# A change to a kernel

A Trainium2 kernel in raw Bass. Each change is traced through the code before it is run; then its result is given, and at the end why.

## The inputs

From the reference program:

~~~python
kernel_name = 'mk_adaln_ffn_d1_seqx_r4_145234'
_drawn_inputs = setup_inputs
def setup_inputs(seed: int=0):
    np.random.seed(seed)
    _w = jnp.asarray
    def _rec_inputs():
        import jax
        import jax.numpy as jnp
        _rk = jax.random.key(seed)
        x = -7.109e-05 + 0.9999 * jax.random.normal(jax.random.fold_in(_rk, 1), (128, 64, 1024), jnp.float32)
        _lenS = 64 - jax.random.randint(jax.random.fold_in(_rk, 7), (128,), 0, max(1, 64 // 4) + 1, jnp.int32)
        _lenS2 = 64 - jax.random.randint(jax.random.fold_in(_rk, 8), (128,), 0, max(1, 64 // 4) + 1, jnp.int32)
        itok_B_0_15 = jax.random.randint(jax.random.fold_in(_rk, 11), (128,), 0, 16, jnp.int32)
        return (x, itok_B_0_15)
    x, itok_B_0_15 = _rec_inputs()
    def _L0_cond_setup():
        import jax, jax.numpy as jnp
        import numpy as np
        NUM_CONDITIONS = 16
        IN_CH = 64
        OUT_CH = 64
        B = 64
        T = 1024
        key = jax.random.key(seed)
        k_x, k_w, k_c = jax.random.split(key, 3)
        x = jax.random.normal(k_x, (B, IN_CH, T), dtype=jnp.float32)
        bound = float(np.sqrt(6.0 / IN_CH))
        weights = jax.random.uniform(k_w, (NUM_CONDITIONS, IN_CH, OUT_CH), dtype=jnp.float32, minval=-bound, maxval=bound)
        condition = jax.random.randint(k_c, (B,), 0, NUM_CONDITIONS, dtype=jnp.int64)
        return {'x': x, 'weights': weights, 'condition': condition}
    _L0_cond_all = _L0_cond_setup()
    _L0_cond_in = {k: v for k, v in _L0_cond_all.items() if k in ('weights',)}
    del _L0_cond_all
    def _L0_ffn_setup():
        import jax, jax.numpy as jnp
        import numpy as np
        C_CLAMP = 0.5
        EPS = 1e-06
        key = jax.random.key(seed)
        ks = jax.random.split(key, 6)
        B_, S, D, O, R, E = (4, 512, 1024, 1024, 16, 8)
        x = jax.random.normal(ks[0], (B_, S, D), dtype=jnp.float32)
        W = jax.random.normal(ks[1], (O, D), dtype=jnp.float32) * (1.0 / np.sqrt(D))
        b = jax.random.normal(ks[2], (O,), dtype=jnp.float32) * 0.01
        A = jax.random.normal(ks[3], (E, D, R), dtype=jnp.float32) * (1.0 / np.sqrt(D))
        Bm = jax.random.normal(ks[4], (E, R, O), dtype=jnp.float32) * (1.0 / np.sqrt(R))
        p_scores = jax.random.uniform(ks[5], (E,), dtype=jnp.float32)
        return {'x': x, 'W': W, 'b': b, 'A': A, 'B': Bm, 'p_scores': p_scores}
    _L0_ffn_all = _L0_ffn_setup()
    _L0_ffn_in = {k: v for k, v in _L0_ffn_all.items() if k in ('W', 'b', 'A', 'B', 'p_scores')}
    del _L0_ffn_all
    return {'x': x, 'itok_B_0_15': itok_B_0_15, 'L0_cond_weights': _L0_cond_in['weights'], 'L0_ffn_W': _L0_ffn_in['W'], 'L0_ffn_b': _L0_ffn_in['b'], 'L0_ffn_A': _L0_ffn_in['A'], 'L0_ffn_B': _L0_ffn_in['B'], 'L0_ffn_p_scores': _L0_ffn_in['p_scores']}
def setup_inputs(seed=0):
    import zlib
    import numpy as np
    out = dict(_drawn_inputs(seed))
    spreads = {}
    factors = {'L0_ffn_b': 8.0}
    for name, (base, spread) in spreads.items():
        noise = np.random.default_rng([zlib.crc32(name.encode()), seed]).standard_normal(out[name].shape)
        drawn = base * np.exp(spread * noise) if base else spread * noise
        out[name] = jnp.asarray(drawn.astype(out[name].dtype))
    for name, factor in factors.items():
        out[name] = (out[name] * factor).astype(out[name].dtype)
    return out
~~~

## The kernel

This version passes the check below. Parts that the changes do not touch are left out, as marked.

~~~python
import concourse.bass as bass
from concourse import mybir
from contextlib import ExitStack
def conditioned_clamped_low_rank_linear_kernel(
    nc: bass.Bass,
    x: bass.AP,
    condition: bass.AP,
    cond_w: bass.AP,
    w: bass.AP,
    b: bass.AP,
    a: bass.AP,
    bm: bass.AP,
    p_scores: bass.AP,
    out: bass.AP,
):
    fp32 = mybir.dt.float32
    fp32r = mybir.dt.float32r
    bf16 = mybir.dt.bfloat16
    i32 = mybir.dt.int32
    ALU = mybir.AluOpType
    ACT = mybir.ActivationFunctionType
    B, C, D = x.shape
    E = cond_w.shape[1]
    _, X, R = a.shape
    P = 128
    PER = P // C
    TILES = B // PER
    PAIRS = TILES // 2
    KC = D // P
    HC = KC // 2
    H = D // 2
    XR = X * R
    WARM = 8
    STEPS = PAIRS // 2
    CLAMP, EPS = 0.5, 1e-6
    W11, W21, W22, T1, T2, T3, T4 = range(7)
    W12 = T4
    W_ORDER = (W11, W12, W21, W22)
    T_ORDER = (T4, T2, T1, T3)
    S1, S2, S3, S4 = range(4)
    S_ORDER = (S2, S3, S1, S4)
# ... lines 42 to 47 left out
    with ctx:
        def sb(name, shape, dt):
            return ctx.enter_context(nc.sbuf_tensor(name, shape, dt))
        def pb(name, shape):
            return ctx.enter_context(nc.psum_tensor(name, shape, fp32))
        def sem(name):
            return ctx.enter_context(nc.semaphore(name))
        with ExitStack() as loaded:
            w_hi_raw, w_lo_raw = (loaded.enter_context(nc.sbuf_tensor(name, [P, 7, HC, H], fp32))
                                  for name in ("w_hi_raw", "w_lo_raw"))
            a_lo_raw = loaded.enter_context(nc.sbuf_tensor("a_lo_raw", [P, KC, XR], fp32))
            b_lo_raw = loaded.enter_context(nc.sbuf_tensor("b_lo_raw", [P, D], fp32))
            u_raw = loaded.enter_context(nc.sbuf_tensor("u_raw", [P, 2 * P], fp32))
# ... lines 61 to 64 left out
        u_lo = sb("u_lo", [P, 2 * P], fp32r)
        a_hi = sb("a_hi", [P, KC, XR], fp32r)
        b_hi = sb("b_hi", [P, D], fp32r)
        bias = sb("bias", [P, 3, H], fp32)
        mixer = sb("mixer", [P, 2, P], fp32)
        x_in = sb("x_in", [P, 4, D], fp32)
        y = sb("y", [P, KC, 2, 2 * P], fp32r)
        s_hi = sb("s_hi", [P, 4, HC, P], fp32r)
        s_lo = sb("s_lo", [P, 4, HC, P], fp32r)
        s14 = sb("s14", [P, 2, HC, P], fp32)
        s23 = sb("s23", [P, 2, HC, P], fp32)
        u_hi = sb("u_hi", [P, 2 * P], fp32r)
        z0 = sb("z0", [P, 2, D], fp32)
        z1 = sb("z1", [P, D], fp32)
        squares = sb("squares", [P, D], bf16)
        cond_ids = sb("cond_ids", [1, B], i32)
        stats = sb("stats", [P, 24], fp32)
        half = stats[:, 0:1]
        p_col = stats[:, 1:2]
        table_out = stats[:, 2:3]
        z11_sq, z12_sq = stats[:, 3:4], stats[:, 4:5]
        def stat(n, r):
            return stats[:, 6 + 2 * n + r:7 + 2 * n + r]
        Z_SQ, M_SQ, NORM_Z, NORM_M, TWICE_M, HALF_OVER_M, GAMMA = range(7)
        y_hi, y_lo = y[:, :, 0, :], y[:, :, 1, :]
        lo, up_ = slice(0, H), slice(H, D)
        idle = squares[:, lo]
        raw11 = w_hi_raw[:, T1, :, :]
        raw12 = w_lo_raw[:, T1, :, :]
        raw21 = w_hi_raw[:, T3, :, :]
        raw22 = w_lo_raw[:, T2, :, :]
        raw = {W11: raw11, W12: raw12, W21: raw21, W22: raw22}
        raw_t = {T1: raw12, T2: raw22, T3: w_lo_raw[:, T3, :, :], T4: raw21}
        a_raw = a_lo_raw[:, :, :]
        b_raw = b_lo_raw[:, :]
        mix_ps = pb("mix_ps", [P, 2, H])
        a_ps = pb("a_ps", [P, H])
        b_ps = pb("b_ps", [P, H])
        c_ps = pb("c_ps", [P, H])
        m_ps = pb("m_ps", [P, D])
        u_ps = pb("u_ps", [P, H])
        m_last_ps = mix_ps[:, :, :].rearrange("p h n -> p (h n)")
        x_loaded = [sem(f"x_loaded{s}") for s in range(4)]
        mixer_loaded = [sem(f"mixer_loaded{r}") for r in range(2)]
        out0_stored = sem("out0_stored")
        out1_stored = sem("out1_stored")
        w_loaded = {n: [sem(f"w{name}_{k}_loaded") for k in range(HC)]
                    for n, name in ((W11, "11"), (W12, "12"), (W21, "21"), (W22, "22"))}
# ... lines 113 to 146 left out
        p_done = [None] + [sem(f"p{n}_done") for n in range(1, 8)]
        p1_biased = sem("p1_biased")
        p4_biased = sem("p4_biased")
# ... lines 150 to 152 left out
        z12_ready = sem("z12_ready")
        z21_ready = sem("z21_ready")
        z22_ready = sem("z22_ready")
        z11_squared = sem("z11_squared")
        z12_squared = sem("z12_squared")
        z1_squared = sem("z1_squared")
        m_squared = [sem(f"m{r}_squared") for r in range(2)]
        z0_sum_ready = sem("z0_sum_ready")
        norm_z_ready = [sem(f"norm_z{r}_ready") for r in range(2)]
        norm_m_ready = [sem(f"norm_m{r}_ready") for r in range(2)]
        residual0_ready = sem("residual0_ready")
        residual1_ready = sem("residual1_ready")
        u_done = sem("u_done")
        u_copied = sem("u_copied")
        u_summed = sem("u_summed")
        u_hi_ready = sem("u_hi_ready")
        u_lo_ready = sem("u_lo_ready")
        m_done = [sem(f"m{r}_done") for r in range(2)]
        twice_m_ready = [sem(f"twice_m{r}_ready") for r in range(2)]
        over_m_ready = [sem(f"over_m{r}_ready") for r in range(2)]
        gamma_ready = [sem(f"gamma{r}_ready") for r in range(2)]
        out0_ready = sem("out0_ready")
        out1_ready = sem("out1_ready")
        def steps(engine, step):
            step(0, True, False)
            with engine.Fori(1, STEPS - 1) as i:
                step(i, False, False)
            step(STEPS - 1, False, True)
        def halves(t, h):
            return 2 * t + h + 1
        def s_count(p, n):
            return 4 * (p - 1) + S_ORDER.index(n) + 1
        def w_count(n, k):
            return HC * W_ORDER.index(n) + k + 1
        def t_count(n, g):
            return 2 * T_ORDER.index(n) + g + 1
        def chunks(operand, g):
            return operand[:, 2 * g:2 * g + 2, :]
        def y_part(tile, r, h):
            return tile[:, h * HC:(h + 1) * HC, r * P:(r + 1) * P]
        def mixed(h):
            return mix_ps[:, h, :].rearrange("p (k n) -> p k n", k=HC)
        def mixed_1(h):
            return m_ps[:, h * H:(h + 1) * H].rearrange("p (k n) -> p k n", k=HC)
        def first_condition(engine, t, q):
            n = t * PER + q
            return engine.value_load(cond_ids[0:1, n:n + 1], min_val=0, max_val=E - 1)
        def first_mixer(t, q):
            return mixer[q * C:(q + 1) * C, t, q * C:(q + 1) * C]
        def cond_block(e):
            return cond_w[:, bass.ds(e, 1), :].rearrange("c e d -> c (e d)")
        def s_raw(n):
            return {S1: s14[:, 0, :, :], S4: s14[:, 1, :, :], S2: s23[:, 0, :, :], S3: s23[:, 1, :, :]}[n]
        block = ctx.enter_context(nc.Block())
        @block.sync
        def _(sp):
            def load_mixer(t, r):
                for q in range(PER):
                    e = sp.value_load(cond_ids[0:1, bass.ds(t * PER + q, 1)], min_val=0, max_val=E - 1)
                    sp.dma_start(mixer[q * C:(q + 1) * C, r, q * C:(q + 1) * C],
                                 cond_w[:, bass.ds(e, 1), :].rearrange("c e d -> c (e d)")
                                 ).then_inc(mixer_loaded[r], 16)
            def load_w(n, chunks_of_w=range(HC)):
                for k in chunks_of_w:
                    sp.dma_start(raw[n][:, k, :], w_blocks[n][k]).then_inc(w_loaded[n][k], 16)
            sp.dma_start(cond_ids[:, :], condition.rearrange("(o n) -> o n", o=1)).then_inc(ids_loaded, 16)
            sp.dma_start(x_in[:, 0, :], x_tiles[0]).then_inc(x_loaded[0], 16)
            sp.wait_ge(mixer_zeroed, 1)
            sp.wait_ge(ids_loaded, 16)
            sp.dma_start(first_mixer(0, 0), cond_block(first_condition(sp, 0, 0))).then_inc(mixer_loaded[0], 16)
            sp.dma_start(x_in[:, 1, :], x_tiles[1]).then_inc(x_loaded[1], 16)
            sp.dma_start(first_mixer(1, 0), cond_block(first_condition(sp, 1, 0))).then_inc(mixer_loaded[1], 16)
            load_w(W11, (2, 3))
# ... lines 226 to 234 left out
            for r in range(2):
                sp.dma_start(x_in[:, 2 + r, :], x_tiles[2 + r]).then_inc(x_loaded[2 + r], 16)
            sp.wait_ge(ids_loaded, 16)
            for r in range(2):
                sp.wait_ge(mix_done, halves(r, 1))
                load_mixer(2 + r, r)
            def step(i, first, last):
                for j in range(2):
                    p = 2 * i + j
                    opening, closing = first and j == 0, last and j == 1
                    if opening:
                        continue
                    if first:
                        sp.wait_ge(residual0_ready, 2)
                        sp.dma_start(x_in[:, 0, :], x_tiles[4]).then_inc(x_loaded[0], 16)
                        sp.wait_ge(mix_done, halves(2, 1))
                        load_mixer(4, 0)
                    if not closing:
                        sp.wait_ge(residual1_ready, p)
                        sp.dma_start(x_in[:, 2 * (1 - j) + 1, :], x_tiles[2 * p + 3]
                                     ).then_inc(x_loaded[2 * (1 - j) + 1], 16)
                        sp.wait_ge(mix_done, halves(2 * p + 1, 1))
                        load_mixer(2 * p + 3, 1)
                    sp.wait_ge(out1_ready, p)
                    sp.dma_start(out_tiles[2 * p - 1], z1[:, :]).then_inc(out1_stored, 16)
                    if not first and not closing:
                        sp.wait_ge(residual0_ready, 2 * p)
                        sp.dma_start(x_in[:, 2 * (1 - j), :], x_tiles[2 * p + 2]
                                     ).then_inc(x_loaded[2 * (1 - j)], 16)
                        load_mixer(2 * p + 2, 0)
                    sp.wait_ge(out0_ready, p)
                    sp.dma_start(out_tiles[2 * p - 2], z0[:, 1 - j, :]).then_inc(out0_stored, 16)
            steps(sp, step)
            for h, c in enumerate((lo, up_)):
                sp.wait_ge(out1_ready, PAIRS + h)
                sp.dma_start(out_tiles[TILES - 1][:, c], z1[:, c]).then_inc(out1_stored, 16)
            sp.wait_ge(out0_ready, PAIRS)
            sp.dma_start(out_tiles[TILES - 2][:, lo], z0[:, 1, lo]).then_inc(out0_stored, 16)
            sp.wait_ge(out0_stored, 16 * (PAIRS + 1))
            sp.wait_ge(out1_stored, 16 * (PAIRS + 1))
        @block.gpsimd
        def _(pool):
            def make_s1(p):
                pool.wait_ge(s2_made, p)
                nc.gpsimd.tensor_tensor(s14[:, 0, :, :], s23[:, 0, :, :], s14[:, 0, :, :], ALU.add).then_inc(s1_made, 1)
            def make_s4(p):
                pool.wait_ge(s2_made, p)
                nc.gpsimd.tensor_tensor(s14[:, 1, :, :], s14[:, 1, :, :], s23[:, 0, :, :],
                                        ALU.subtract).then_inc(s4_made, 1)
            def residual1(p, slot):
                pool.wait_ge(z1_squared, p + 1)
                nc.gpsimd.tensor_tensor(z1[:, :], z1[:, :], x_in[:, slot, :], ALU.add).then_inc(residual1_ready, 1)
            def residual0(p, par, h):
                cols = slice(h * H, (h + 1) * H)
                pool.wait_ge(z12_squared if h else z11_squared, p + 1)
                nc.gpsimd.tensor_tensor(z0[:, par, cols], z0[:, par, cols], x_in[:, 2 * par, cols],
                                        ALU.add).then_inc(residual0_ready, 1)
            def norm_z0(p):
                pool.wait_ge(z11_squared, p + 1)
                pool.wait_ge(z12_squared, p + 1)
                nc.gpsimd.tensor_tensor(stat(Z_SQ, 0), z11_sq, z12_sq, ALU.add).then_inc(z0_sum_ready, 1)
                pool.wait_ge(z0_sum_ready, p + 1)
                nc.gpsimd.tensor_tensor(stat(NORM_Z, 0), stat(Z_SQ, 0), half, ALU.pow).then_inc(norm_z_ready[0], 1)
            def norm_z1(p):
                pool.wait_ge(z1_squared, p + 1)
                nc.gpsimd.tensor_tensor(stat(NORM_Z, 1), stat(Z_SQ, 1), half, ALU.pow).then_inc(norm_z_ready[1], 1)
            def norm_m(p, r):
                pool.wait_ge(m_squared[r], p + 1)
                nc.gpsimd.tensor_tensor(stat(NORM_M, r), stat(M_SQ, r), half, ALU.pow).then_inc(norm_m_ready[r], 1)
            nc.gpsimd.memset(squares[:, :], 0.0).then_inc(idle_set, 1)
            nc.gpsimd.memset(half, 0.5).then_inc(half_set, 1)
            pool.wait_ge(half_set, 1)
            def step(i, first, last):
                for j in range(2):
                    p = 2 * i + j
                    opening = first and j == 0
                    if first and j == 1:
                        norm_z1(0)
                        norm_m(0, 1)
                        norm_z0(0)
                    elif not opening:
                        norm_z1(p - 1)
                        residual1(p - 1, 2 * (1 - j) + 1)
                        norm_m(p - 1, 1)
                        make_s1(p)
                        norm_z0(p - 1)
                        residual0(p - 1, 1 - j, 1)
                        make_s4(p)
                    if not opening:
                        residual0(p, j, 0)
                        norm_m(p - 1, 0)
            steps(pool, step)
            norm_m(PAIRS - 1, 1)
            norm_z1(PAIRS - 1)
            norm_m(PAIRS - 1, 0)
            norm_z0(PAIRS - 1)
        @block.scalar
        def _(act):
            def split_w(n, chunks_of_w=range(HC)):
                for k in chunks_of_w:
                    act.wait_ge(w_loaded[n][k], 16)
                    nc.scalar.copy(w_hi[:, n, k, :], raw[n][:, k, :]).then_inc(w_hi_ready, 1)
            def split_t(n, g):
                act.wait_ge({T1: t1_made, T2: t2_made, T3: t3_made, T4: t4_made}[n], g + 1)
                if n == T4:
                    act.wait_ge(plain_done, 4)
                elif n == T1:
                    act.wait_ge(w_lo_ready, w_count(W11, HC - 1))
                elif n == T3:
                    act.wait_ge(t_lo_ready, t_count(T4, g))
                nc.scalar.copy(chunks(w_hi[:, n, :, :], g), chunks(raw_t[n], g)).then_inc(t_hi_ready, 1)
            def split_y(t, r, h, source=mixed):
                act.wait_ge(mix_done, halves(t, h))
                nc.scalar.copy(y_part(y_hi, r, h), source(h)).then_inc(y_hi_ready, 1)
            def copy_y(p, h, first):
                if not first:
                    act.wait_ge(s_lo_ready, s_count(p - 1, S4 if h else S1))
                nc.scalar.copy(s14[:, h, :, :], mixed(h)).then_inc(y_copied, 1)
            def split_s(p, n, first=False):
                act.wait_ge({S1: s1_made, S2: s2_made, S3: s3_made, S4: s4_made}[n], p)
                if not first:
                    act.wait_ge(p_done[{S1: 5, S2: 6, S3: 7, S4: 3}[n]], p - 1)
                nc.scalar.copy(s_hi[:, n, :, :], s_raw(n)).then_inc(s_hi_ready, 1)
            def copy_u(p, first):
                act.wait_ge(u_done, p + 1)
                if not first:
                    act.wait_ge(m_done[0], p)
                nc.scalar.copy(u_raw[:, :], u_ps[:, 2 * P:4 * P]).then_inc(u_copied, 1)
            def split_u(p):
                act.wait_ge(u_summed, p + 1)
                nc.scalar.copy(u_hi[:, :], u_raw[:, :]).then_inc(u_hi_ready, 1)
            def square_z11(p, par, opening):
                act.wait_ge(z11_ready, p + 1)
                if not opening:
                    act.wait_ge(z12_squared, p)
                    act.wait_ge(m_squared[1], p)
                    act.wait_ge(z0_sum_ready, p)
                nc.scalar.activation(squares[:, lo], z0[:, par, lo], ACT.Square,
                                     accum_out=z11_sq).then_inc(z11_squared, 1)
            def square_z12(p, par, before):
                act.wait_ge(z12_ready, p + 1)
                act.wait_ge(before, p + 1)
                nc.scalar.activation(squares[:, lo], z0[:, par, up_], ACT.Square,
                                     accum_out=z12_sq).then_inc(z12_squared, 1)
            def square_z1(p, opening):
                act.wait_ge(z21_ready, p + 1)
                act.wait_ge(z22_ready, p + 1)
                if opening:
                    act.wait_ge(z12_squared, 1)
                else:
                    act.wait_ge(m_squared[0], p)
                    act.wait_ge(norm_z_ready[1], p)
                nc.scalar.activation(squares[:, :], z1[:, :], ACT.Square,
                                     accum_out=stat(Z_SQ, 1)).then_inc(z1_squared, 1)
            def square_m1(p, opening):
                act.wait_ge(m_done[1], p + 1)
                act.wait_ge(z1_squared, p + 1)
                if not opening:
                    act.wait_ge(norm_m_ready[1], p)
                nc.scalar.activation(squares[:, :], m_ps[:, :], ACT.Square,
                                     accum_out=stat(M_SQ, 1)).then_inc(m_squared[1], 1)
            def square_m0(p, first):
                act.wait_ge(m_done[0], p + 1)
                act.wait_ge(z11_squared, p + 2)
                if not first:
                    act.wait_ge(norm_m_ready[0], p)
                nc.scalar.activation(squares[:, :], m_ps[:, :], ACT.Square,
                                     accum_out=stat(M_SQ, 0)).then_inc(m_squared[0], 1)
            act.dma_start(raw11[:, 0, :], w_blocks[W11][0]).then_inc(w_loaded[W11][0], 16)
            act.wait_ge(half_set, 1)
            nc.scalar.activation(table_out, half, ACT.Square).then_inc(table_loaded, 1)
            act.wait_ge(mixer_zeroed, 1)
            act.wait_ge(ids_loaded, 16)
# ... lines 408 to 448 left out
            def step(i, first, last):
                for j in range(2):
                    p = 2 * i + j
                    opening, closing = first and j == 0, last and j == 1
                    if opening:
                        continue
                    if not first:
                        split_s(p, S2)
                        square_z12(p - 1, 1 - j, m_squared[1])
                        for n in (S3, S1, S4):
                            split_s(p, n)
                    square_z11(p, j, False)
                    if first:
                        split_s(p, S4, True)
                    copy_u(p, False)
                    square_m0(p - 1, first)
                    split_u(p)
                    if not closing:
                        for h in range(2):
                            split_y(2 * p + 2, 0, h)
                            copy_y(p + 1, h, False)
                        for h in range(2):
                            split_y(2 * p + 3, 1, h)
                    if not closing:
                        square_z1(p, False)
                        square_m1(p, False)
            steps(act, step)
            act.wait_ge(m_done[1], PAIRS)
            act.wait_ge(m_squared[0], PAIRS - 1)
            act.wait_ge(norm_m_ready[1], PAIRS - 1)
            nc.scalar.activation(squares[:, :], m_ps[:, :], ACT.Square,
                                 accum_out=stat(M_SQ, 1)).then_inc(m_squared[1], 1)
            act.wait_ge(z21_ready, PAIRS)
            act.wait_ge(z22_ready, PAIRS)
            act.wait_ge(m_squared[1], PAIRS)
            act.wait_ge(norm_z_ready[1], PAIRS - 1)
            nc.scalar.activation(squares[:, :], z1[:, :], ACT.Square,
                                 accum_out=stat(Z_SQ, 1)).then_inc(z1_squared, 1)
            act.wait_ge(m_done[0], PAIRS)
            act.wait_ge(z1_squared, PAIRS)
            act.wait_ge(norm_m_ready[0], PAIRS - 1)
            nc.scalar.activation(squares[:, :], m_last_ps, ACT.Square,
                                 accum_out=stat(M_SQ, 0)).then_inc(m_squared[0], 1)
            square_z12(PAIRS - 1, 1, m_squared[0])
            act.wait_ge(out0_ready, PAIRS + 1)
            act.dma_start(out_tiles[TILES - 2][:, up_], z0[:, 1, up_]).then_inc(out0_stored, 16)
        @block.vector
        def _(dve):
            def split_w(n, chunks_of_w=range(HC)):
                for k in chunks_of_w:
                    dve.wait_ge(w_hi_ready, w_count(n, k))
                    nc.vector.tensor_tensor(w_lo[:, n, k, :], raw[n][:, k, :], w_hi[:, n, k, :].bitcast(fp32),
                                            ALU.subtract).then_inc(w_lo_ready, 1)
            def make_t3(g):
                nc.vector.tensor_tensor(chunks(raw_t[T3], g), chunks(raw22, g), chunks(raw12, g), ALU.subtract
                                        ).then_inc(t3_made, 1)
            def make_t1(g):
                dve.wait_ge(t3_made, g + 1)
                dve.wait_ge(w_lo_ready, w_count(W12, 2 * g + 1))
                nc.vector.tensor_tensor(chunks(raw_t[T1], g), chunks(raw12, g), chunks(raw11, g), ALU.subtract
                                        ).then_inc(t1_made, 1)
            def make_t2(g):
                dve.wait_ge(t1_made, g + 1)
                dve.wait_ge(w_lo_ready, w_count(W22, 2 * g + 1))
                nc.vector.tensor_tensor(chunks(raw_t[T2], g), chunks(raw22, g), chunks(raw_t[T1], g), ALU.subtract
                                        ).then_inc(t2_made, 1)
            def make_t4(g):
                dve.wait_ge(t2_made, g + 1)
                dve.wait_ge(w_lo_ready, w_count(W21, 2 * g + 1))
                nc.vector.tensor_tensor(chunks(raw_t[T4], g), chunks(raw21, g), chunks(raw_t[T2], g), ALU.subtract
                                        ).then_inc(t4_made, 1)
            def split_t(n, g):
                dve.wait_ge(t_hi_ready, t_count(n, g))
                if n == T2:
                    dve.wait_ge(t4_made, g + 1)
                elif n == T1:
                    dve.wait_ge(t2_made, g + 1)
                nc.vector.tensor_tensor(chunks(w_lo[:, n, :, :], g), chunks(raw_t[n], g),
                                        chunks(w_hi[:, n, :, :], g).bitcast(fp32), ALU.subtract
                                        ).then_inc(t_lo_ready, 1)
            def split_y(p, r, h, opening=False, source=mixed):
                dve.wait_ge(y_hi_ready, halves(2 * p + r, h))
                if r == 0 and not opening:
                    dve.wait_ge(y_copied, 2 * p + h - 1)
                nc.vector.tensor_tensor(y_part(y_lo, r, h), source(h), y_part(y_hi, r, h).bitcast(fp32),
                                        ALU.subtract).then_inc(y_lo_ready, 1)
            def make_s3(p, first):
                dve.wait_ge(y_copied, 2 * p - 1)
                if not first:
                    dve.wait_ge(s_lo_ready, s_count(p - 1, S3))
                nc.vector.tensor_tensor(s23[:, 1, :, :], s14[:, 0, :, :], mixed(0), ALU.subtract).then_inc(s3_made, 1)
            def make_s2(p, first):
                dve.wait_ge(s3_made, p)
                if not first:
                    dve.wait_ge(s1_made, p - 1)
                    dve.wait_ge(s4_made, p - 1)
                nc.vector.tensor_tensor(s23[:, 0, :, :], mixed(1), s23[:, 1, :, :], ALU.subtract).then_inc(s2_made, 1)
            def split_s(p, n):
                dve.wait_ge(s_hi_ready, s_count(p, n))
                nc.vector.tensor_tensor(s_lo[:, n, :, :], s_raw(n), s_hi[:, n, :, :].bitcast(fp32),
                                        ALU.subtract).then_inc(s_lo_ready, 1)
            def sum_u(p):
                dve.wait_ge(u_copied, p + 1)
                nc.vector.tensor_tensor(u_raw[:, :], u_ps[:, 0:2 * P], u_raw[:, :], ALU.add).then_inc(u_summed, 1)
            def split_u(p):
                dve.wait_ge(u_hi_ready, p + 1)
                nc.vector.tensor_tensor(u_lo[:, :], u_raw[:, :], u_hi[:, :].bitcast(fp32),
                                        ALU.subtract).then_inc(u_lo_ready, 1)
            def make_gamma(p, r):
                dve.wait_ge(norm_m_ready[r], p + 1)
                nc.vector.tensor_scalar(stat(TWICE_M, r), stat(NORM_M, r), EPS, 1.0 / CLAMP, ALU.add,
                                        ALU.mult).then_inc(twice_m_ready[r], 1)
                dve.wait_ge(twice_m_ready[r], p + 1)
                nc.vector.reciprocal(stat(HALF_OVER_M, r), stat(TWICE_M, r)).then_inc(over_m_ready[r], 1)
                dve.wait_ge(norm_z_ready[r], p + 1)
                dve.wait_ge(over_m_ready[r], p + 1)
                nc.vector.tensor_scalar(stat(GAMMA, r), stat(NORM_Z, r), stat(HALF_OVER_M, r), 1.0, ALU.mult,
                                        ALU.min).then_inc(gamma_ready[r], 1)
            def add_m0(p, par):
                dve.wait_ge(gamma_ready[0], p + 1)
                dve.wait_ge(residual0_ready, 2 * p + 2)
                nc.vector.scalar_tensor_tensor(out=z0[:, par, :], in0=m_ps[:, :], scalar=stat(GAMMA, 0), in1=z0[:, par, :],
                                               op0=ALU.mult, op1=ALU.add).then_inc(out0_ready, 1)
            def add_m1(p):
                dve.wait_ge(gamma_ready[1], p + 1)
                dve.wait_ge(residual1_ready, p + 1)
                nc.vector.scalar_tensor_tensor(out=z1[:, :], in0=m_ps[:, :], scalar=stat(GAMMA, 1), in1=z1[:, :],
                                               op0=ALU.mult, op1=ALU.add).then_inc(out1_ready, 1)
            def make_u2(p, par):
                dve.wait_ge(p_done[6], p)
                dve.wait_ge(p1_biased, p)
                nc.vector.tensor_tensor(z0[:, par, up_], b_ps[:, :], z0[:, par, up_], ALU.add).then_inc(u2_ready, 1)
            def make_u3(p, par):
                dve.wait_ge(p_done[7], p)
                dve.wait_ge(u2_ready, p)
                nc.vector.tensor_tensor(z1[:, up_], b_ps[:, :], z0[:, par, up_], ALU.add).then_inc(u3_ready, 1)
            def make_z11(p, par):
                dve.wait_ge(p_done[2], p)
                nc.vector.tensor_tensor(z0[:, par, lo], b_ps[:, :], bias[:, 0, :], ALU.add).then_inc(z11_ready, 1)
            def make_z12(p, par):
                dve.wait_ge(p_done[3], p)
                nc.vector.tensor_tensor(z0[:, par, up_], c_ps[:, :], z0[:, par, up_], ALU.add).then_inc(z12_ready, 1)
            def make_z22(p):
                dve.wait_ge(p_done[5], p)
                nc.vector.tensor_tensor(z1[:, up_], c_ps[:, :], z1[:, up_], ALU.add).then_inc(z22_ready, 1)
            def add_p4_bias(p):
                dve.wait_ge(p_done[4], p)
                dve.wait_ge(out1_stored, 16 * p)
                nc.vector.tensor_tensor(z1[:, lo], a_ps[:, :], bias[:, 2, :], ALU.add).then_inc(p4_biased, 1)
            def bias_p1(p, par):
                dve.wait_ge(p_done[1], p)
                nc.vector.tensor_tensor(z0[:, par, up_], b_ps[:, :], bias[:, 1, :], ALU.add).then_inc(p1_biased, 1)
# ... lines 601 to 615 left out
            dve.wait_ge(plain_done, 5)
            nc.vector.tensor_tensor(z0[:, 0, lo], b_ps[:, :], bias[:, 0, :], ALU.add).then_inc(z11_ready, 1)
            dve.wait_ge(b_hi_ready, 1)
            nc.vector.tensor_tensor(b_lo[:, :], b_raw, b_hi[:, :].bitcast(fp32), ALU.subtract).then_inc(b_lo_ready, 1)
# ... lines 620 to 623 left out
            dve.wait_ge(plain_done, 6)
            nc.vector.tensor_tensor(z1[:, lo], a_ps[:, :], bias[:, 0, :], ALU.add).then_inc(z21_ready, 1)
            make_t2(0)
            sum_u(0)
            make_t2(1)
            split_u(0)
            dve.wait_ge(plain_done, 7)
            nc.vector.tensor_tensor(z0[:, 0, up_], c_ps[:, :], bias[:, 1, :], ALU.add).then_inc(z12_ready, 1)
            make_t4(0)
            for h in range(2):
                split_y(1, 0, h)
            make_t4(1)
            dve.wait_ge(plain_done, 8)
            nc.vector.tensor_tensor(z1[:, up_], m_ps[:, lo], bias[:, 1, :], ALU.add).then_inc(z22_ready, 1)
            dve.wait_ge(z11_squared, 1)
            dve.wait_ge(z12_squared, 1)
            nc.vector.tensor_tensor(z0[:, 0, :], z0[:, 0, :], x_in[:, 0, :], ALU.add).then_inc(residual0_ready, 2)
            split_t(T4, 0)
            split_t(T4, 1)
# ... lines 643 to 648 left out
            dve.wait_ge(z1_squared, 1)
            nc.vector.tensor_tensor(z1[:, :], z1[:, :], x_in[:, 1, :], ALU.add).then_inc(residual1_ready, 1)
            make_gamma(0, 1)
            add_m1(0)
            split_t(T2, 1)
            split_s(1, S2)
            dve.wait_ge(s2_made, 1)
            nc.vector.tensor_tensor(s14[:, 0, :, :], s23[:, 0, :, :], s14[:, 0, :, :], ALU.add).then_inc(s1_made, 1)
            split_t(T1, 0)
            make_z11(1, 1)
# ... lines 659 to 669 left out
            def step(i, first, last):
                for j in range(2):
                    p = 2 * i + j
                    closing = last and j == 1
                    if first and j == 0:
                        continue
                    if not first:
                        make_z12(p - 1, 1 - j)
                        split_s(p, S2)
                        make_gamma(p - 1, 1)
                        add_m1(p - 1)
                        dve.wait_ge(out0_stored, 16 * (p - 1))
                        bias_p1(p, j)
                        for n in (S3, S1, S4):
                            split_s(p, n)
                        make_z11(p, j)
                        sum_u(p)
                        add_p4_bias(p)
                    make_gamma(p - 1, 0)
                    add_m0(p - 1, 1 - j)
                    split_u(p)
                    if not first:
                        make_u2(p, j)
                    if not closing:
                        for h in range(2):
                            split_y(p + 1, 0, h)
                    make_u3(p, j)
                    dve.wait_ge(p4_biased, p)
                    dve.wait_ge(u3_ready, p)
                    nc.vector.tensor_tensor(z1[:, lo], z1[:, lo], z1[:, up_], ALU.add).then_inc(z21_ready, 1)
                    dve.wait_ge(z21_ready, p + 1)
                    make_z22(p)
                    if not closing:
                        split_y(p + 1, 1, 0)
                        make_s3(p + 1, False)
                        split_y(p + 1, 1, 1)
                        make_s2(p + 1, False)
            steps(dve, step)
            dve.wait_ge(z21_ready, PAIRS)
            dve.wait_ge(z22_ready, PAIRS)
            nc.vector.tensor_tensor(x_in[:, 3, :], z1[:, :], x_in[:, 3, :], ALU.add).then_inc(residual1_ready, 1)
            make_gamma(PAIRS - 1, 1)
            def close_1(c):
                nc.vector.scalar_tensor_tensor(out=z1[:, c], in0=m_ps[:, c], scalar=stat(GAMMA, 1), in1=x_in[:, 3, c],
                                               op0=ALU.mult, op1=ALU.add).then_inc(out1_ready, 1)
            dve.wait_ge(z1_squared, PAIRS)
            dve.wait_ge(gamma_ready[1], PAIRS)
            dve.wait_ge(residual1_ready, PAIRS)
            close_1(lo)
            make_z12(PAIRS - 1, 1)
            close_1(up_)
            dve.wait_ge(z12_ready, PAIRS)
            nc.vector.tensor_tensor(x_in[:, 2, up_], z0[:, 1, up_], x_in[:, 2, up_], ALU.add).then_inc(residual0_ready, 1)
            make_gamma(PAIRS - 1, 0)
            dve.wait_ge(gamma_ready[0], PAIRS)
            dve.wait_ge(residual0_ready, 2 * PAIRS)
            for c, x_sum in ((lo, z0[:, 1, lo]), (up_, x_in[:, 2, up_])):
                nc.vector.scalar_tensor_tensor(out=z0[:, 1, c], in0=m_last_ps[:, c], scalar=stat(GAMMA, 0), in1=x_sum,
                                               op0=ALU.mult, op1=ALU.add).then_inc(out0_ready, 1)
        @block.tensor
        def _(pe):
            def mix(r, slot, h, source=mixed):
                for k in range(HC):
                    made = nc.tensor.matmul(source(h)[:, k, :],
                                            x_in[:, slot, (h * HC + k) * P:(h * HC + k + 1) * P],
                                            mixer[:, r, :], start=True, stop=True)
                made.then_inc(mix_done, 1)
            def product(bank, hi, lo_, n, start=True, stop=True, w_arrives=False, group_open=False):
                for k in range(HC):
                    if w_arrives:
                        pe.wait_ge(w_hi_ready, w_count(n, k))
                        pe.wait_ge(w_lo_ready, w_count(n, k))
                    passes = [(hi, w_hi), (hi, w_lo), (lo_, w_hi)]
                    for i, (left, right) in enumerate(passes):
                        summed = nc.tensor.matmul(bank, left[:, k, :], right[:, n, k, :],
                                                  start=(start and k == 0 and i == 0),
                                                  stop=(stop and k == HC - 1 and i == 2),
                                                  skip_group_check=stop and not start and not group_open)
                return summed
            def product_y(bank, r, h, n, start=True):
                return product(bank[:, :], y_part(y_hi, r, h), y_part(y_lo, r, h), n, start)
            def product_s(bank, s, n, start=True):
                return product(bank[:, :], s_hi[:, s, :, :], s_lo[:, s, :, :], n, start)
            def plain(bank, r, h, n):
                product(bank, y_part(y_hi, r, h), y_part(y_lo, r, h), n, h == 0, h == 1, r == 0, True
                        ).then_inc(plain_done, 1)
            def y_ready(t, h):
                pe.wait_ge(y_hi_ready, halves(t, h))
                pe.wait_ge(y_lo_ready, halves(t, h))
            def s_ready(p, n):
                pe.wait_ge(s_hi_ready, s_count(p, n))
                pe.wait_ge(s_lo_ready, s_count(p, n))
            def u_ready(p):
                pe.wait_ge(u_hi_ready, p + 1)
                pe.wait_ge(u_lo_ready, p + 1)
            def down(p):
                def both(k):
                    return nc.tensor.matmul(u_ps[:, :], a_hi[:, k, :], y[:, k, :, :], start=(k == 0), stop=(k == KC - 1))
                both(0)
                for k in range(KC):
                    nc.tensor.matmul(u_ps[:, 0:2 * P], a_lo[:, k, :], y[:, k, 0, :], start=False, stop=False)
                for k in range(1, HC):
                    both(k)
                pe.wait_ge(y_lo_ready, halves(2 * p + 1, 1))
                for k in range(HC, KC):
                    summed = both(k)
                summed.then_inc(u_done, 1)
            def up(r, m):
                part = slice(r * P, (r + 1) * P)
                passes = [(u_hi, b_hi), (u_hi, b_lo), (u_lo, b_hi)]
                for n, (left, right) in enumerate(passes):
                    for h in range(2):
                        c = slice(h * H, (h + 1) * H)
                        summed = nc.tensor.matmul(m[:, c], left[:, part], right[:, c], start=(n == 0), stop=(n == 2))
                summed.then_inc(m_done[r], 1)
            def mix_next_0(i, j, p):
                pe.wait_ge(x_loaded[2 * (1 - j)], 16 * (i + j + 1))
                pe.wait_ge(mixer_loaded[0], 16 * PER * (p + 2))
                pe.wait_ge(s3_made, p)
                mix(0, 2 * (1 - j), 0)
                pe.wait_ge(s2_made, p)
                mix(0, 2 * (1 - j), 1)
            def mix_next_1(i, j, p):
                pe.wait_ge(x_loaded[2 * (1 - j) + 1], 16 * (i + j + 1))
                pe.wait_ge(mixer_loaded[1], 16 * PER * (p + 2))
                for h in range(2):
                    pe.wait_ge(y_lo_ready, halves(2 * p + 2, h))
                    mix(1, 2 * (1 - j) + 1, h)
# ... lines 798 to 833 left out
            def step(i, first, last):
                for j in range(2):
                    p = 2 * i + j
                    closing = last and j == 1
                    if first and j == 0:
                        continue
                    y_ready(2 * p, 0)
                    if first:
                        pe.wait_ge(z11_ready, 1)
                    else:
                        pe.wait_ge(u3_ready, p - 1)
                    product_y(b_ps, 0, 0, W11).then_inc(p_done[1], 1)
                    pe.wait_ge(y_hi_ready, halves(2 * p + 1, 1))
                    pe.wait_ge(y_lo_ready, halves(2 * p + 1, 0))
                    down(p)
                    pe.wait_ge(p1_biased, p)
                    product_y(b_ps, 0, 1, W21, False).then_inc(p_done[2], 1)
                    pe.wait_ge(out1_ready, p)
                    up(0, m_ps)
                    if first:
                        pe.wait_ge(z21_ready, 1)
                        pe.wait_ge(t_hi_ready, t_count(T4, 1))
                        pe.wait_ge(t_lo_ready, t_count(T4, 1))
                    else:
                        pe.wait_ge(p4_biased, p - 1)
                    product_y(a_ps, 1, 1, T4).then_inc(p_done[4], 1)
                    s_ready(p, S2)
                    if first:
                        pe.wait_ge(t_hi_ready, t_count(T2, 1))
                        pe.wait_ge(t_lo_ready, t_count(T2, 1))
                    pe.wait_ge(z11_ready, p + 1)
                    product_s(b_ps, S2, T2).then_inc(p_done[6], 1)
                    if not closing:
                        mix_next_0(i, j, p)
                    s_ready(p, S1)
                    if first:
                        pe.wait_ge(t_hi_ready, t_count(T1, 1))
                        pe.wait_ge(t_lo_ready, t_count(T1, 1))
                    pe.wait_ge(z12_ready, p)
                    product_s(c_ps, S1, T1).then_inc(p_done[5], 1)
                    s_ready(p, S3)
                    if first:
                        pe.wait_ge(t_hi_ready, t_count(T3, 1))
                        pe.wait_ge(t_lo_ready, t_count(T3, 1))
                    pe.wait_ge(u2_ready, p)
                    product_s(b_ps, S3, T3).then_inc(p_done[7], 1)
                    if not closing:
                        mix_next_1(i, j, p)
                    u_ready(p)
                    pe.wait_ge(out0_ready, p)
                    up(1, m_ps)
                    if closing:
                        up(0, m_last_ps)
                    s_ready(p, S4)
                    pe.wait_ge(z22_ready, p + 1)
                    product_s(c_ps, S4, W22, False).then_inc(p_done[3], 1)
            steps(pe, step)
_INS = ['x', 'itok_B_0_15', 'L0_cond_weights', 'L0_ffn_W', 'L0_ffn_b', 'L0_ffn_A', 'L0_ffn_B', 'L0_ffn_p_scores']
def kernel(**inputs):
    import numpy as _np
    import concourse.bacc as _bacc
    from concourse import mybir as _mybir
    from concourse.bass_utils import run_bass_kernel_spmd as _run
    nc = _bacc.Bacc("TRN2", target_bir_lowering=False, num_devices=1)
    arrays, args = {}, []
    laid_out = dict(inputs)
    laid_out['L0_ffn_W'] = _np.transpose(inputs['L0_ffn_W'])
    laid_out['L0_ffn_A'] = _np.transpose(inputs['L0_ffn_A'], (1, 0, 2))
    laid_out['L0_cond_weights'] = _np.transpose(inputs['L0_cond_weights'], (1, 0, 2))
    for name in _INS:
        a = _np.ascontiguousarray(laid_out[name])
        arrays[f"in_{name}_dram"] = a
        args.append(nc.dram_tensor(f"in_{name}_dram", a.shape, _mybir.dt.from_np(a.dtype), kind="ExternalInput").ap())
    shape = inputs['x'].shape
    args.append(nc.dram_tensor("out_0_dram", shape, _mybir.dt.float32, kind="ExternalOutput").ap())
    conditioned_clamped_low_rank_linear_kernel(nc, *args)
    r = _run(nc, [arrays], core_ids=[0])
    return r.results[0]["out_0_dram"]
~~~

## The check

Each version is built for the chip and then run in the instruction-level simulator with its race detector on. The run must end, and the outputs must be finite and agree with the reference within bounds. A version can fail by a data race, a semaphore race, a deadlock, NaN or inf, wrong values, a read of memory that it has not written, or a refusal by the build. The simulator fills memory that was never written with NaN and refuses most reads of bytes that still belong to an earlier tile.

## Change 1, to the kernel above

~~~diff
--- before.py
+++ after.py
@@ -83,11 +83,14 @@
         p_col = stats[:, 1:2]
         table_out = stats[:, 2:3]
         z11_sq, z12_sq = stats[:, 3:4], stats[:, 4:5]
+        z12_last_sq, z0_part = stats[:, 5:6], stats[:, 20:21]
         def stat(n, r):
             return stats[:, 6 + 2 * n + r:7 + 2 * n + r]
         Z_SQ, M_SQ, NORM_Z, NORM_M, TWICE_M, HALF_OVER_M, GAMMA = range(7)
         y_hi, y_lo = y[:, :, 0, :], y[:, :, 1, :]
         lo, up_ = slice(0, H), slice(H, D)
+        Q = H // 2
+        third, fourth = slice(H, H + Q), slice(H + Q, D)
         idle = squares[:, lo]
         raw11 = w_hi_raw[:, T1, :, :]
         raw12 = w_lo_raw[:, T1, :, :]
@@ -173,6 +176,9 @@
         gamma_ready = [sem(f"gamma{r}_ready") for r in range(2)]
         out0_ready = sem("out0_ready")
         out1_ready = sem("out1_ready")
+        z0_part_ready = sem("z0_part_ready")
+        z12_p5_added = sem("z12_p5_added")
+        scaled_ready = sem("scaled_ready")
         def steps(engine, step):
             step(0, True, False)
             with engine.Fori(1, STEPS - 1) as i:
@@ -327,7 +333,11 @@
             norm_m(PAIRS - 1, 1)
             norm_z1(PAIRS - 1)
             norm_m(PAIRS - 1, 0)
-            norm_z0(PAIRS - 1)
+            pool.wait_ge(z0_sum_ready, PAIRS)
+            nc.gpsimd.tensor_tensor(stat(NORM_Z, 0), stat(Z_SQ, 0), half, ALU.pow).then_inc(norm_z_ready[0], 1)
+            pool.wait_ge(scaled_ready, 1)
+            pool.wait_ge(residual0_ready, 2 * PAIRS + 1)
+            nc.gpsimd.tensor_tensor(z0[:, 1, fourth], z0[:, 1, fourth], x_in[:, 2, fourth], ALU.add).then_inc(out0_ready, 1)
         @block.scalar
         def _(act):
             def split_w(n, chunks_of_w=range(HC)):
@@ -489,8 +499,17 @@
             act.wait_ge(norm_m_ready[0], PAIRS - 1)
             nc.scalar.activation(squares[:, :], m_last_ps, ACT.Square,
                                  accum_out=stat(M_SQ, 0)).then_inc(m_squared[0], 1)
-            square_z12(PAIRS - 1, 1, m_squared[0])
-            act.wait_ge(out0_ready, PAIRS + 1)
+            act.wait_ge(m_squared[0], PAIRS)
+            act.wait_ge(z0_sum_ready, PAIRS - 1)
+            act.wait_ge(z12_ready, PAIRS)
+            nc.scalar.activation(squares[:, 0:Q], z0[:, 1, third], ACT.Square, accum_out=z12_sq).then_inc(z12_squared, 1)
+            act.wait_ge(z12_ready, PAIRS + 1)
+            nc.scalar.activation(squares[:, Q:H], z0[:, 1, fourth], ACT.Square,
+                                 accum_out=z12_last_sq).then_inc(z12_squared, 1)
+            act.wait_ge(gamma_ready[0], PAIRS)
+            nc.scalar.activation(z0[:, 1, fourth], m_last_ps[:, fourth], ACT.Copy, scale=stat(GAMMA, 0)
+                                 ).then_inc(scaled_ready, 1)
+            act.wait_ge(out0_ready, PAIRS + 2)
             act.dma_start(out_tiles[TILES - 2][:, up_], z0[:, 1, up_]).then_inc(out0_stored, 16)
         @block.vector
         def _(dve):
@@ -705,6 +724,8 @@
                         split_y(p + 1, 1, 1)
                         make_s2(p + 1, False)
             steps(dve, step)
+            dve.wait_ge(p_done[5], PAIRS - 1)
+            nc.vector.tensor_tensor(z0[:, 1, third], c_ps[:, 0:Q], z0[:, 1, third], ALU.add).then_inc(z12_p5_added, 1)
             dve.wait_ge(z21_ready, PAIRS)
             dve.wait_ge(z22_ready, PAIRS)
             nc.vector.tensor_tensor(x_in[:, 3, :], z1[:, :], x_in[:, 3, :], ALU.add).then_inc(residual1_ready, 1)
@@ -716,14 +737,24 @@
             dve.wait_ge(gamma_ready[1], PAIRS)
             dve.wait_ge(residual1_ready, PAIRS)
             close_1(lo)
-            make_z12(PAIRS - 1, 1)
+            dve.wait_ge(z12_p5_added, 1)
+            for n, (c, p3) in enumerate(((third, a_ps[:, 0:Q]), (fourth, c_ps[:, Q:H]))):
+                dve.wait_ge(p_done[3], PAIRS - 1 + n)
+                nc.vector.tensor_tensor(z0[:, 1, c], p3, z0[:, 1, c], ALU.add).then_inc(z12_ready, 1)
+            dve.wait_ge(z11_squared, PAIRS)
+            dve.wait_ge(z12_squared, PAIRS)
+            nc.vector.tensor_tensor(z0_part, z11_sq, z12_sq, ALU.add).then_inc(z0_part_ready, 1)
+            for n, c in enumerate((third, fourth)):
+                dve.wait_ge(z12_ready, PAIRS + n)
+                nc.vector.tensor_tensor(x_in[:, 2, c], z0[:, 1, c], x_in[:, 2, c], ALU.add).then_inc(residual0_ready, 1)
+            dve.wait_ge(z0_part_ready, 1)
+            dve.wait_ge(z12_squared, PAIRS + 1)
+            nc.vector.tensor_tensor(stat(Z_SQ, 0), z0_part, z12_last_sq, ALU.add).then_inc(z0_sum_ready, 1)
             close_1(up_)
-            dve.wait_ge(z12_ready, PAIRS)
-            nc.vector.tensor_tensor(x_in[:, 2, up_], z0[:, 1, up_], x_in[:, 2, up_], ALU.add).then_inc(residual0_ready, 1)
             make_gamma(PAIRS - 1, 0)
             dve.wait_ge(gamma_ready[0], PAIRS)
-            dve.wait_ge(residual0_ready, 2 * PAIRS)
-            for c, x_sum in ((lo, z0[:, 1, lo]), (up_, x_in[:, 2, up_])):
+            dve.wait_ge(residual0_ready, 2 * PAIRS + 1)
+            for c, x_sum in ((lo, z0[:, 1, lo]), (third, x_in[:, 2, third])):
                 nc.vector.scalar_tensor_tensor(out=z0[:, 1, c], in0=m_last_ps[:, c], scalar=stat(GAMMA, 0), in1=x_sum,
                                                op0=ALU.mult, op1=ALU.add).then_inc(out0_ready, 1)
         @block.tensor
@@ -734,22 +765,22 @@
                                             x_in[:, slot, (h * HC + k) * P:(h * HC + k + 1) * P],
                                             mixer[:, r, :], start=True, stop=True)
                 made.then_inc(mix_done, 1)
-            def product(bank, hi, lo_, n, start=True, stop=True, w_arrives=False, group_open=False):
+            def product(bank, hi, lo_, n, start=True, stop=True, w_arrives=False, group_open=False, c=slice(0, H)):
                 for k in range(HC):
                     if w_arrives:
                         pe.wait_ge(w_hi_ready, w_count(n, k))
                         pe.wait_ge(w_lo_ready, w_count(n, k))
                     passes = [(hi, w_hi), (hi, w_lo), (lo_, w_hi)]
                     for i, (left, right) in enumerate(passes):
-                        summed = nc.tensor.matmul(bank, left[:, k, :], right[:, n, k, :],
+                        summed = nc.tensor.matmul(bank, left[:, k, :], right[:, n, k, c],
                                                   start=(start and k == 0 and i == 0),
                                                   stop=(stop and k == HC - 1 and i == 2),
                                                   skip_group_check=stop and not start and not group_open)
                 return summed
             def product_y(bank, r, h, n, start=True):
                 return product(bank[:, :], y_part(y_hi, r, h), y_part(y_lo, r, h), n, start)
-            def product_s(bank, s, n, start=True):
-                return product(bank[:, :], s_hi[:, s, :, :], s_lo[:, s, :, :], n, start)
+            def product_s(bank, s, n, start=True, c=slice(0, H)):
+                return product(bank[:, c], s_hi[:, s, :, :], s_lo[:, s, :, :], n, start, c=c)
             def plain(bank, r, h, n):
                 product(bank, y_part(y_hi, r, h), y_part(y_lo, r, h), n, h == 0, h == 1, r == 0, True
                         ).then_inc(plain_done, 1)
@@ -886,7 +917,13 @@
                         up(0, m_last_ps)
                     s_ready(p, S4)
                     pe.wait_ge(z22_ready, p + 1)
-                    product_s(c_ps, S4, W22, False).then_inc(p_done[3], 1)
+                    if closing:
+                        pe.wait_ge(p4_biased, p)
+                        product_s(a_ps, S4, W22, True, slice(0, Q)).then_inc(p_done[3], 1)
+                        pe.wait_ge(z12_p5_added, 1)
+                        product_s(c_ps, S4, W22, False, slice(Q, H)).then_inc(p_done[3], 1)
+                    else:
+                        product_s(c_ps, S4, W22, False).then_inc(p_done[3], 1)
             steps(pe, step)
 _INS = ['x', 'itok_B_0_15', 'L0_cond_weights', 'L0_ffn_W', 'L0_ffn_b', 'L0_ffn_A', 'L0_ffn_B', 'L0_ffn_p_scores']
 def kernel(**inputs):
~~~

### Trace

1. Hunks in order.
 - Stats columns 5 and 20 get names; `Q`, `third`, `fourth` are added.
 - Three semaphores are added: `z0_part_ready`, `z12_p5_added`, `scaled_ready`.
 - Pool tail: the last `norm_z0` becomes a wait on `z0_sum_ready` and a pow, then an add on `z0[:, 1, fourth]` that increments `out0_ready`.
 - ACT tail: two quarter squares, a scaled Copy from `m_last_ps[:, fourth]` into `z0`, and a wait of `PAIRS + 2` before the store.
 - DVE tail: an early P5 add from `c_ps`, two quarter z12 adds from `a_ps` and `c_ps`, two quarter residuals, a split sum of squares, `close_1(up_)` moved later, and final outputs for `lo` and `third` only.
 - PE: `product` and `product_s` take columns; the closing P3 is split over `a_ps` and `c_ps`.

2. Sizes. B=128, C=64, so PER=2, TILES=64, PAIRS=32, STEPS=16, H=512, Q=256. `stat(n, r)` covers columns 6 to 19, so columns 5 and 20 overlap no printed name and fit in 24. `third` is 512:768 and `fourth` is 768:1024.

3. PE closing at p=31. Can the P3 product on `a_ps[:, 0:Q]` overwrite P4 before it is read? `pe.wait_ge(p4_biased, p)` waits for 31, which `add_p4_bias(31)` supplies, so the bank is free. It starts with start=True and no later use of P4 exists. The second product has start=False on `c_ps[:, Q:H]`; S1·T1 has set those column bits, so it accumulates. The right operand is sliced by the same `c`, so widths are 256 on both sides.

4. Does PE's `z12_p5_added` wait form a cycle? DVE issues that add straight after its steps, waiting only for `p_done[5]` at 31, which PE gives before this point. The DVE loop's last waits (u3, z22) also need only earlier PE work. There is no cycle. The read of `c_ps[:, 0:Q]` completes before PE writes the same bank. `z0[:, 1, third]` was written by `make_u2(31)`, whose `u2_ready` DVE waited for in `make_u3`.

5. Counts of `p_done[3]`: p=1..30 give 30, closing gives 31 and 32. The DVE loop waits 31, then 32. When it reads `a_ps`, PE is on `c_ps`, another bank; `c_ps` is read after 32. Values: third gets u2 + P5 + P3, fourth gets u2 + (P5 + P3). Both match the old formula.

6. Counts of `z12_ready`: 31 before the tail, then 32 and 33. ACT waits 32 for third and 33 for fourth. `z12_squared` goes 31, 32, 33; DVE waits 32 before reading `z12_sq` and 33 before `z12_last_sq`. The scratch halves `0:Q` and `Q:H` are disjoint, and `m_squared[0]` at 32 covers the previous full write.

7. Sum of squares. `z0_sum_ready` has 31 pool increments, then the DVE one makes 32. DVE overwrites `stat(Z_SQ, 0)` after having waited `norm_z_ready[0]` at 31 in `make_gamma(30, 0)`, so pool's read of the old value is over. ACT's wait of 31 can only be met by pool, since DVE's increment needs `z12_squared` 33, which comes after that ACT wait. Pool's pow waits 32. `make_gamma(31, 0)` then gets `norm_z_ready[0]` 32, without a cycle.

8. `residual0_ready`: 2 at the opening, 31 first-half adds, 30 second-half adds, total 63; the two DVE adds make 65. Both DVE and pool wait `2 * PAIRS + 1` = 65, the full total, so mixed increments cannot satisfy them early.

9. ACT's Copy writes `z0[:, 1, fourth]`. Is DVE's residual read of it finished? `gamma_ready[0]` 32 comes from a later DVE instruction on a strict FIFO queue. Pool reads the Copy after `scaled_ready` and touches only SBUF, which is legal. The Copy's scale is a per-partition operand, legal on ACT.

10. Banks during the Copy. `m_last_ps` spans two banks; both third and fourth are in the second. ACT reads `m_last_ps[:, fourth]` after `gamma_ready[0]` 32, and DVE reads `m_last_ps[:, third]` after the same count and 65 residuals. No wait orders the two reads. The Trainium skill's PSUM page says that ScalarE and VectorE reads of one bank and quadrant collide even at disjoint columns. DVE does `lo`, a 512-column instruction, first; ACT's 256 columns probably finish during it, so an overlap in time is possible but not the usual schedule. This is a real hazard; whether the detector objects to read against read is not shown.

11. `out0_ready` now has two producers in the tail. Before it, `add_m0` for pairs 0..30 gives 31. Tail increments: DVE `lo`, DVE `third`, pool `fourth`, reaching 34. ACT waits `PAIRS + 2` = 34, which needs all three, so its store of `up_` is sound. Who else waits? SP has `sp.wait_ge(out0_ready, PAIRS)`, that is 32, and then `sp.dma_start(out_tiles[TILES - 2][:, lo], z0[:, 1, lo])`.

12. Can pool supply the 32nd increment? Pool's add waits `scaled_ready` 1 and `residual0_ready` 65. `scaled_ready` needs ACT's Copy, which needs only `gamma_ready[0]` 32 and earlier ACT work. Neither chain includes DVE's `lo` output instruction. DVE's `lo` starts from the same gamma event and has 512 PSUM columns; pool comes behind a 256-column Copy and a 256-column add. Nothing orders pool's increment against DVE's. If pool is first, SP sees 32 while `z0[:, 1, lo]` is still being written, and stores unfinished data. In the earlier code DVE alone incremented `out0_ready`, so 32 could mean only `lo`.

13. Remaining: `out1_ready` still goes 32 for `lo` and 33 for `up_`, both on DVE; moving `close_1(up_)` later blocks nobody the z0 chain needs. `out0_stored` still totals PAIRS+1 stores.

14. Weighing. The arithmetic, counts and absence of cycles hold up. Two faults remain. The unordered pair of bank reads in step 10 depends on how reads are judged. The `out0_ready` wait of 32 can be met either by DVE's `lo` or by pool's `fourth`, on the face of the semaphore itself, with an unordered store of `lo` as the consequence. The forecast is a semaphore race on `out0_ready` at SP, with a data race or bank conflict as the less likely report.

Verdict before the run: it fails with a semaphore race (chance of passing: 7 in 100).

### Result

The version failed with a data race.

~~~text
PsumBankConflict: PSUM bank conflict (core 0): DVE READ(mix_ps) and the earlier Activation READ(mix_ps) both use PSUM bank 1, partitions 0-31, and nothing orders them: the earlier instruction is Activation instruction #572 and engine DVE is only synchronized with Activation instructions through #571.
Prior Instruction I-1121 : ACT Activation wait:S[gamma0_ready]>=32 out=[dt.float32@z0_set+1792:[[2048, 128], [1, 256]]] in=[dt.float32@mix_ps_set+768:[[1024, 128], [1, 256]], 0, dt.float32@stats_set+18:[[24, 128], [1, 1]], 0] func=ActivationFunctionType.Copy  update:S[scaled_ready]++1
Current Instruction I-1710 : DVE TensorScalarPtr out=[dt.float32@z0_set+1536:[[2048, 128], [1, 256]]] in=[dt.float32@mix_ps_set+512:[[1024, 128], [1, 256]], dt.float32@stats_set+18:[[24, 128], [1, 1]], dt.float32@x_in_set+2560:[[4096, 128], [1, 256]]] op0=AluOpType.mult reverse0=False op1=AluOpType.add reverse1=False apply_transpose=False is_tensor_scalar_addr=False is_scalar_tensor_tensor=True is_tensor_tensor_scan=False negate_second_output=False  update:S[out0_ready]++1
~~~

## Trying a fix

Step 10 found it: ACT's Copy (I-1121, offset 768) and DVE's `third` output (I-1710, offset 512) read bank 1 of `mix_ps`, both behind `gamma0_ready` 32. DVE's second output must wait for `scaled_ready`. Step 12's early `out0_ready` increment needs pool to wait for `lo`.

~~~diff
--- before.py
+++ after.py
@@ -337,4 +337,5 @@
             nc.gpsimd.tensor_tensor(stat(NORM_Z, 0), stat(Z_SQ, 0), half, ALU.pow).then_inc(norm_z_ready[0], 1)
             pool.wait_ge(scaled_ready, 1)
+            pool.wait_ge(out0_ready, PAIRS)
             pool.wait_ge(residual0_ready, 2 * PAIRS + 1)
             nc.gpsimd.tensor_tensor(z0[:, 1, fourth], z0[:, 1, fourth], x_in[:, 2, fourth], ALU.add).then_inc(out0_ready, 1)
@@ -756,4 +757,6 @@
             dve.wait_ge(residual0_ready, 2 * PAIRS + 1)
             for c, x_sum in ((lo, z0[:, 1, lo]), (third, x_in[:, 2, third])):
+                if c is third:
+                    dve.wait_ge(scaled_ready, 1)
                 nc.vector.scalar_tensor_tensor(out=z0[:, 1, c], in0=m_last_ps[:, c], scalar=stat(GAMMA, 0), in1=x_sum,
                                                op0=ALU.mult, op1=ALU.add).then_inc(out0_ready, 1)
~~~

DVE's bank 1 read now follows ACT's Copy, while `lo` stays free in bank 0. Pool's increment follows the 32nd, which only DVE's `lo` can give after 31 loop increments. ACT still counts 34. The Copy needs only `gamma0_ready` 32 and DVE's `lo` precedes the new wait, so no cycle forms. A fault hidden in the remaining stores is the main risk, and a small one. Chance of passing: 93 in 100.

The patched version passed the check.

The pass confirms that the wait on `scaled_ready` orders the two bank 1 reads and that neither new wait deadlocks; the patched version was not run on a chip. It cures the fault. It gives up the overlap of the Copy with DVE's `third` output, and of Pool's add with `lo`. A semaphore of its own for Pool's increment would leave the add free. No run tested Pool's new wait alone, so the need for it rests on the code and not on a run.

## Why change 1 failed

Two engines that access one PSUM bank and quadrant at once collide, even when both read and their columns are disjoint. The rule comes from the Trainium skill's page "PSUM — Partial Sum Buffer". Before the change DVE alone read `m_last_ps` after ACT's square, and `norm_m` and `make_gamma` ordered that square first. On a chip the hazard is real if the reads overlap: that page reports an error status and wrong data.

The trace in hindsight. Step 10 found the reported pair, the bank and the missing wait. Step 14 then ranked it below the semaphore race, because step 10 left open "whether the detector objects to read against read" and leaned on likely timing. The PSUM page lists ScalarE read with VectorE read among the pairs that collide, and the check looks for order, not for likely overlap.

Steps 11 and 12 name a second fault, at SP's `sp.wait_ge(out0_ready, PAIRS)`. The message does not report it, and no run showed it. In the patched version Pool waits for the same count before its add, so its increment is ordered after the one from DVE's `lo`.

The recounts of 65, 33 and 34 hold.

To carry over. When a change hands part of a PSUM tile to a second engine, check by bank and 32-partition quadrant, reads against reads included, that a semaphore orders the two engines' accesses. Disjoint columns and a favourable schedule give no order.
